# A change to a kernel

A Trainium2 kernel in raw Bass. Each change is traced through the code before it is run; then its result is given, and at the end why.

## The inputs

From the reference program:

~~~python
kernel_name = 'mk_adaln_d1_jaxref_r8_807a4a'
~~~

The reference program's inputs, by name, type and shape:

~~~text
L0_attn_x: float32 [16, 256, 128]
L0_attn_W_Q: float32 [128, 128]
L0_attn_W_K: float32 [128, 128]
L0_attn_W_V: float32 [128, 128]
L0_attn_W_O: float32 [128, 128]
L0_ffn_ln_w: float32 [128]
L0_ffn_Wg: float32 [128, 8]
L0_ffn_bg: float32 [8]
L0_ffn_W1a: float32 [8, 128, 512]
L0_ffn_b1a: float32 [8, 512]
L0_ffn_W1b: float32 [8, 128, 512]
L0_ffn_b1b: float32 [8, 512]
L0_ffn_W2: float32 [8, 512, 128]
L0_ffn_b2: float32 [8, 128]
L0_c: float32 [16, 128]
L0_wmod: float32 [128, 768]
~~~

## The kernel

This version passes the check below. Parts that the changes do not touch are left out, as marked.

~~~python
from contextlib import ExitStack
import numpy as np
import concourse.bass as bass
from concourse import mybir
F32 = mybir.dt.float32
F16 = mybir.dt.float16
BF16 = mybir.dt.bfloat16
I32 = mybir.dt.int32
U32 = mybir.dt.uint32
ALU = mybir.AluOpType
ACT = mybir.ActivationFunctionType
AX = mybir.AxisListType
P = 128
B, S, D = 16, 256, 128
H, DK = 16, 8
E, K, F = 8, 2, 512
NS = S // P
HG = 4
SLOT = P // HG
FB = F // P
TS = 256
NT = (B * S * K + E * (TS - 1)) // TS
REGION = B * S + TS
ROWS = E * REGION + TS
ROWW = D + 4
W_IDX, W_WGT = D, D + 1
NOUT = B * S * K
CHUNK = F // NS
# ... lines 29 to 32 left out
C_COS, C_SIN, C_E, C_BASE, C_TOK, C_POW, C_J = 0, 8, 16, 24, 32, 36, 40
NC32 = C_J + NT + 1
class Steps:
    def __init__(self, sem, names):
        self.sem, self.names = sem, names.split()
    def after(self, n, name):
        return times(n, len(self.names), self.names.index(name) + 1)
def times(n, k, c=0):
    m, r, unroll = n
    return m * (unroll * k) + (r * k + c)
def plus(n, by):
    m, r, unroll = n
    return m + (r + by) // unroll, (r + by) % unroll, unroll
def due(count):
    return not isinstance(count, int) or count > 0
def build(nc, x_in, wq, wk, wv, wo, ln_w, wg, bg, w1a, b1a, w1b, b1b, w2, b2, c_in, wmod, const32,
          const16, constb, dummy_in, out):
    ctx = ExitStack()
    with ctx:
        def sb(name, shape, dt=F32):
            return ctx.enter_context(nc.sbuf_tensor(name, shape, dt))
        def sem(name):
            return ctx.enter_context(nc.semaphore(name))
        def steps(name, names):
            return Steps(sem(name), names)
        mod_rows = nc.dram_tensor("mod_rows", [B, 4 * D], F32).ap()
        rows = nc.dram_tensor("expert_rows", [ROWS, ROWW], F32).ap()
        outs = nc.dram_tensor("expert_outs", [NOUT, D], F32).ap()
        c32 = sb("c32", [P, NC32])
        c16 = sb("c16", [P, 3, P], F16)
        cb = sb("cb", [P, 2, P], BF16)
        ident32 = sb("ident32", [P, P])
        ident16, before16, ones16 = c16[:, 0, :], c16[:, 1, :], c16[:, 2, :]
        mask_q, mask_k = cb[:, 0, :], cb[:, 1, :]
        wraw = sb("wraw", [P, 4, D])
        wmod_sb = sb("wmod_sb", [P, 6 * D])
        c_sb = sb("c_sb", [B, D])
        silu_c = sb("silu_c", [P, B])
        mod_sb = sb("mod_sb", [B, 4 * D])
        mod_t = sb("mod_t", [P, B])
        scale_in = sb("scale_in", [P, B])
        shift_in = sb("shift_in", [P, B])
        w_hi = sb("w_hi", [P, 4, D], F16)
        w_lo = sb("w_lo", [P, 4, D], F16)
        wg_sb = sb("wg_sb", [P, E])
        bg_sb = sb("bg_sb", [P, E])
        lnw_sb = sb("lnw_sb", [P, D])
        b1_rows = sb("b1_rows", [E * FB, 2, P])
        b1_sb = sb("b1_sb", [P, 2, E * FB])
        b2_sb = sb("b2_sb", [P, E, D])
        we_hi = sb("we_hi", [P, 3, E * F], F16)
        we_lo = sb("we_lo", [P, 3, E * F], F16)
        dummy_sb = sb("dummy_sb", [P, NS, ROWW])
        x_sb = sb("x_sb", [P, B * NS, D])
# ... lines 87 to 101 left out
        k_pad = sb("k_pad", [P, 2, H, S], F16)
# ... lines 103 to 112 left out
        gated = sb("gated", [P, NS, D])
# ... lines 114 to 118 left out
        h_s = sb("h_s", [P, NS, D])
        h_m = sb("h_m", [P, NS, D])
        square = sb("square", [P, NS, D])
# ... lines 122 to 136 left out
        filled = sb("filled", [P, E])
# ... lines 138 to 140 left out
        tok = sb("tok", [P, K, NS])
        send = sb("send", [P, 2, K, NS, ROWW])
        tab = sb("tab", [P, 8, E])
        tab_i = sb("tab_i", [P, 2, E], I32)
# ... lines 145 to 147 left out
        tile_row = sb("tile_row", [P, NT + 1], I32)
# ... lines 149 to 151 left out
        xt = sb("xt", [P, 2, 2, TS], F16)
        silu_a = sb("silu_a", [P, FB, TS])
        h32 = sb("h32", [P, FB, TS])
        hh = sb("hh", [P, 2, FB, TS], F16)
        hl = sb("hl", [P, 2, FB, TS], F16)
        yb = sb("yb", [P, 2, NS, D])
        y_sb = sb("y_sb", [P, 4, NS, D])
        gb_sb = k_pad[:, 0].rearrange("p h t -> p (h t)").bitcast(F32).rearrange("p (b d) -> p b d", d=D)
        free = we_lo[:].rearrange("p n f -> p (n f)").bitcast(F32)
# ... lines 161 to 182 stand in the diff
        pe0 = steps("pe0", "x_t proj0 proj1 t0 t1")
        vecn = steps("vecn", "stats0 stats1 aggr0 aggr1 var xhat0 xhat1")
        pooln = steps("pooln", "rstd")
        vec0 = steps("vec0", "cos0 sin0a sin0b cos1 sin1a sin1b hi0 hi1")
        act0 = steps("act0", "h32 h_hi v0 v1 khi0 khi1 w_hi ev0 ev1")
        pool0 = steps("pool0", "h_lo zero_m turn0 turn1 qlo0 klo0 qlo1 klo1 w_lo")
        rows_ready, max_ready = sem("rows_ready"), sem("max_ready")
        vec1 = steps("vec1", "m0a m1a m0b m1b")
        pe1 = steps("pe1", "ta tb")
        act1 = steps("act1", "v_aug eva evb")
        cols_ready, probs_ready, probs_used, group_saved = sem("cols_ready"), sem("probs_ready"), sem("probs_used"), sem("group_saved")
        pe3a = steps("pe3a", "o0 o1 on_t wo")
        vec3a = steps("vec3a", "rs0 on0 rs1 on1 on_lo gated")
        act3a = steps("act3a", "on_hi")
        pool3a = steps("pool3a", "resid")
        pe3b = steps("pe3b", "xn_t logits")
        vec3b = steps("vec3b", "stats0 stats1 aggr0 aggr1 var xhat0 xhat1 ms xn0 xn1 logits max0 max1 idx0 idx1 idxf chosen member gap")
        act3b = steps("act3b", "sq0 sq1 xn_t xn_hi egap")
        pool3b = steps("pool3b", "rstd scaled shifted rms xn_lo")
        pe_rank = steps("pe_rank", "ranks")
        vec_place = steps("vec_place", "rank filled den w1 at w2 pos_f pos_i copy tok tok_on")
        sent = [sem("sent0"), sem("sent1")]
        table = sem("table")
        padded = sem("padded")
        g_arrived = [sem(f"g_arrived{r}") for r in range(4)]
        named = steps("named", "number weight")
        pe_x = sem("pe_x")
        act_x = sem("act_x")
        pe_ab, act_silu, vec_h, act_hh, vec_hl = sem("pe_ab"), sem("act_silu"), sem("vec_h"), sem("act_hh"), sem("vec_hl")
        pe_y, vec_y, act_y = sem("pe_y"), sem("vec_y"), sem("act_y")
        y_sent = [sem(f"y_sent{r}") for r in range(4)]
        y_back = [sem(f"y_back{r}") for r in range(4)]
# ... lines 215 to 222 stand in the diff
            def one(i):
                iteration(number(i), *(0 <= i + n < B for n in (-3, -2, -1, 0, 1, 2, 3)))
            for i in range(-3, 5):
                one(i)
            with eng.Fori(2, (B - 3) // 2) as m:
                iteration((m, 1, 2), *[True] * 7)
# ... lines 229 to 234 stand in the diff
            regs = [eng.alloc_register(f"expert{r}") for r in range(4)]
            before = [eng.alloc_register(f"expert_before{r}") for r in range(2)]
            def read(j):
                m, r, _ = j
                if r == 0:
                    for n in range(2):
                        eng.reg_mov(before[n], regs[2 + n] if due(times(j, 1)) else 0)
                    eng.load(regs, tile_e[0:1, bass.ds(4 * m, 4)])
# ... lines 243 to 256 stand in the diff
        w1b_v = w1b.rearrange("e d (h f) -> e h d f", h=NS)
        w2_v = w2.rearrange("e (h c f) d -> e h f c d", h=NS, f=P)
# ... lines 259 to 277 stand in the diff
                    if due(pool0.after(plus(b, -2), "w_lo")):
                        sp.wait_ge(pool0.sem, pool0.after(plus(b, -2), "w_lo"))
                    sp.dma_start(wstage[:, par, 0, :], w1a_v[m, par]).then_inc(wstage_in[par], 16)
                    sp.dma_start(wstage[:, par, 1, :], w1b_v[m, par]).then_inc(wstage_in[par], 16)
                    sp.dma_start(wstage[:, par, 2, :].rearrange("p (c d) -> p c d", d=D), w2_v[m, par]).then_inc(wstage_in[par], 16)
                if s2:
                    m, par, _ = i
                    if due(pool3b.after(plus(i, -2), "shifted")):
                        sp.wait_ge(pool3b.sem, pool3b.after(plus(i, -2), "shifted"))
                    sp.dma_start(mod_b[:, par, :], mod_rows[bass.ds(times(i, 1), 1), :].broadcast_to([P, 4 * D])).then_inc(mod_in[par], 16)
                if s0:
                    b = plus(i, 2)
                    par = b[1]
                    sp.wait_ge(act0.sem, act0.after(b, "ev1"))
                    for half in range(2):
                        if due(times(plus(b, -2), H, 8 * (half + 1))):
                            sp.wait_ge(cols_ready, times(plus(b, -2), H, 8 * (half + 1)))
                        for g in range(HG):
                            at = slice(SLOT * g, SLOT * g + SLOT)
                            heads = k_pad[at, par, :, :].rearrange("p (j g) t -> p j g t", g=HG)[:, 2 * half:2 * half + 2, g, :]
                            sp.dma_start(heads, qk_t[at, par, HG + 2 * half:HG + 2 * half + 2, :]).then_inc(pad_in[half][par][g], 16)
# ... lines 299 to 312 stand in the diff
                    sp.wait_ge(pe_x, times(plus(j, -4), 1, 1))
                    sp.nop(nofuse=True)
                    sp.wait_ge(named.sem, named.after(plus(j, -4), "weight"))
                    sp.nop(nofuse=True)
                v = sp.value_load(tile_row[0:1, bass.ds(times(j, 1), 1)], min_val=0, max_val=ROWS - TS)
                sp.dma_start(g_in[:, r, :, :], rows[bass.ds(v, TS), :].rearrange("(s p) w -> p s w", p=P)).then_inc(g_arrived[r], 16)
            in_fours(sp, 0, NT, load)
            for r in range(4):
                sp.wait_ge(y_sent[r], 32 * ((NT - r + 3) // 4))
            back = outs.rearrange("(b s p k) d -> b p s k d", s=NS, p=P, k=K)
            def finish(n):
                m, r, _ = n
                if due(times(plus(n, -4), 1, 1)):
                    sp.wait_ge(pool_sum, times(plus(n, -4), 1, 1))
                sp.dma_start(y_in[:, r], back[times(n, 1)]).then_inc(y_back[r], 16)
            in_fours(sp, 0, B, finish)
            for r in range(4):
# ... lines 330 to 337 stand in the diff
            nc.gpsimd.memset(send[:], 0.0).then_inc(init_pool, 1)
            pool.wait_ge(consts_in, 16 * N_CONST)
            pool.wait_ge(init_vec, 2)
            power = c32[:, C_POW:C_POW + NS]
            def send_rows(b, n):
                s, k = n // K, n % K
                pool.wait_ge(vec_place.sem, vec_place.after(b, "tok"))
                pool.nop(nofuse=True)
                pool.indirect_dma_start(out=rows, out_offset=bass.IndirectOffsetOnAxis(ap=pos_i[:, b[1], s, k:k + 1], axis=0),
                                        in_=send[:, b[1], k, s, :], in_offset=None).then_inc(sent[b[1]], 16)
            def iteration(i, placing, routing, closing, s2, s1, s0, norm):
                bn, b0, ba, bb, bs = plus(i, 3), plus(i, 2), plus(i, -1), plus(i, -2), plus(i, -3)
                if s0:
                    pool.wait_ge(act0.sem, act0.after(b0, "h_hi"))
                    nc.gpsimd.tensor_tensor(ht_lo[:], ht32[:], ht_hi[:], ALU.subtract).then_inc(pool0.sem, 1)
                    if due(pe1.after(plus(b0, -2), "tb")):
# ... lines 354 to 356 left out
                if routing:
                    par = bb[1]
# ... lines 359 to 361 left out
                    nc.gpsimd.tensor_tensor(h_s[:], xhat3[:], mod_b[:, par, 2 * D:3 * D].unsqueeze(1).broadcast_to([P, NS, D]), ALU.mult).then_inc(pool3b.sem, 1)
# ... lines 363 to 376 left out
                    pool.wait_ge(vec3a.sem, vec3a.after(ba, "gated"))
# ... lines 378 to 392 left out
                if s0:
                    at = bass.ds(times(b0, CHUNK), CHUNK)
                    pool.wait_ge(act0.sem, act0.after(b0, "w_hi"))
# ... lines 396 to 399 left out
            def low_parts(b, s):
                slots = qk_tok[:, b[1], s].rearrange("p h (c w) -> p h c w", w=DK)
                pool.wait_ge(vec0.sem, vec0.after(b, f"hi{s}"))
                nc.gpsimd.tensor_tensor(slots[:, 0:H, 1, :], turned[:, s, 0:H], slots[:, 0:H, 0, :], ALU.subtract).then_inc(pool0.sem, 1)
                pool.wait_ge(act0.sem, act0.after(b, f"khi{s}"))
                nc.gpsimd.tensor_tensor(slots[:, H:, 2, :], turned[:, s, H:], slots[:, H:, 0, :], ALU.subtract).then_inc(pool0.sem, 1)
# ... lines 406 to 414 left out
            def scatter(j, more=True):
# ... lines 416 to 420 left out
                for s in range(NS):
                    pool.indirect_dma_start(out=outs, out_offset=bass.IndirectOffsetOnAxis(ap=number_of[:, r, s:s + 1], axis=0),
# ... lines 423 to 425 left out
            in_fours(pool, 0, NT - 2, scatter)
            scatter(tile_number(NT - 2), False)
            scatter(tile_number(NT - 1), False)
# ... lines 429 to 459 stand in the diff
                        if due(times(i, H, k - 3)):
                            act.wait_ge(probs_used, times(i, H, k - 3))
                        nc.scalar.activation(probs[:, k % 4], col_bank[k % 2][:, 0:S + P], ACT.Exp, scale=SM_SCALE).then_inc(probs_ready, 1)
# ... lines 463 to 466 left out
                    if s1:
                        if k == 2:
                            act.wait_ge(act0.sem, act0.after(b1, "v1"))
                            nc.scalar.activation(v_aug[:, b1[1], :, :, 0:DK], v_sb[:, b1[1]].rearrange("p s (h w) -> p s h w", w=DK), ACT.Copy).then_inc(act1.sem, 1)
                        if k == 9:
                            save_queries(b1, 0)
                    if s0:
                        if k == 0:
                            act.wait_ge(pe0.sem, pe0.after(b0, "x_t"))
                            at = bass.ds(times(b0, 1), 1)
                            nc.scalar.activation(ht32[:], chain_a[:, 0:S], ACT.Identity, scale=scale_in[:, at], bias=shift_in[:, at]).then_inc(act0.sem, 1)
                            nc.scalar.activation(ht_hi[:], chain_a[:, 0:S], ACT.Identity, scale=scale_in[:, at], bias=shift_in[:, at]).then_inc(act0.sem, 1)
                        if k in (3, 4):
                            t = k - 3
                            act.wait_ge(pe0.sem, pe0.after(b0, f"proj{t}"))
                            nc.scalar.activation(v_sb[:, b0[1], t, :], (chain_b, chain_a)[t][:, 2 * D:3 * D], ACT.Copy).then_inc(act0.sem, 1)
# ... lines 483 to 490 left out
                        if k in (10, 12):
# ... lines 492 to 494 left out
                            nc.scalar.activation(qk_t[:, b0[1], :, P * t:P * t + P], half.rearrange("p (j t) -> p j t", t=P), ACT.Copy).then_inc(act0.sem, 1)
                    if closing and k == 6:
                        act.wait_ge(pe3a.sem, pe3a.after(ba, "on_t"))
                        nc.scalar.activation(on_hi[:], tail_bank[:, 0:S], ACT.Copy).then_inc(act3a.sem, 1)
                    if routing:
                        if k == 6:
                            act.wait_ge(pool3b.sem, pool3b.after(bb, "shifted"))
                            for t in range(NS):
                                nc.scalar.activation(square[:, t], h_m[:, t], ACT.Square, accum_out=ssum[:, t:t + 1]).then_inc(act3b.sem, 1)
                        if k == 11:
                            act.wait_ge(pe3b.sem, pe3b.after(bb, "xn_t"))
                            nc.scalar.activation(xn_t[:], tail_bank[:, 0:S], ACT.Copy).then_inc(act3b.sem, 1)
                            if due(times((bb[0], 0, 1), 64)):
                                act.wait_ge(sent[bb[1]], times((bb[0], 0, 1), 64))
                            nc.scalar.activation(send[:, bb[1], 0, :, 0:D].bitcast(F16)[:, :, 0:D], xn[:], ACT.Copy).then_inc(act3b.sem, 1)
# ... lines 510 to 514 left out
            def save_group(b, j):
                act.wait_ge(probs_used, times(b, H, HG * (j + 1)))
                nc.scalar.activation(o_t[:, b[1], j, :], o_bank[:, 0:S], ACT.Copy).then_inc(group_saved, 1)
            def save_queries(b, half):
                act.wait_ge(pe1.sem, pe1.after(b, "t" + "ab"[half]))
# ... lines 520 to 525 stand in the diff
                if due(times(plus(j, -2), FB, FB)):
                    act.wait_ge(pe_ab, times(plus(j, -2), FB, FB))
                nc.scalar.activation(xt[:, j[1] % 2], (chain_a16, chain_b16)[j[1] % 2][:, 0:2 * TS].rearrange("p (h t) -> p h t", t=TS), ACT.Copy).then_inc(act_x, 1)
            def high(j, f):
                act.wait_ge(vec_h, times(j, FB, f + 1))
                if due(times(plus(j, -2), 1, 1)):
                    act.wait_ge(pe_y, times(plus(j, -2), 1, 1))
                nc.scalar.activation(hh[:, j[1] % 2, f], h32[:, f], ACT.Copy).then_inc(act_hh, 1)
            def weigh(j):
                r = j[1]
                if due(times((j[0], 0, 1), 32)):
# ... lines 537 to 539 left out
                for s in range(NS):
                    nc.scalar.activation(y_sb[:, r, s], yb[:, r % 2, s], ACT.Copy, scale=weight_of[:, r, s:s + 1]).then_inc(act_y, 1)
            experts = experts_of(act)
            def tile(j, more=True, finished=True):
                e = experts(j)[0]
                for f in range(FB):
                    act.wait_ge(pe_ab, times(j, FB, f + 1))
                    if due(times(plus(j, -1), FB, f + 1)):
                        act.wait_ge(vec_h, times(plus(j, -1), FB, f + 1))
                    nc.scalar.activation(silu_a[:, f], banks[f][:, 0:TS], ACT.Silu, bias=b1_sb[:, 0, bass.ds(e * FB + f, 1)]).then_inc(act_silu, 1)
# ... lines 550 to 555 left out
                high(j, FB - 1)
# ... lines 557 to 564 left out
            def store(n):
                m, r, _ = n
                act.wait_ge(vec_res, times(n, 1, 1))
                act.dma_start(out_v[times(n, 1)], res[:, r]).then_inc(out_done[r], 16)
            in_fours(act, 0, B, store)
        @block.vector
        def _(vec):
# ... lines 572 to 599 stand in the diff
                for s in range(NS):
                    nc.vector.bn_stats(st[:, s], x_sb[:, bass.ds(times(b, NS, s), 1), :].rearrange("p o d -> p (o d)")).then_inc(vecs.sem, 1)
                vec.wait_ge(vecs.sem, vecs.after(b, "stats1"))
                vec.nop(nofuse=True)
# ... lines 604 to 606 left out
                nc.vector.tensor_scalar(ve[:], mv[:, :, 1], EPS_LN, None, ALU.add).then_inc(vecs.sem, 1)
            def normed(b, vecs, pools, mv, rstd, xhat):
                vec.wait_ge(pools.sem, pools.after(b, "rstd"))
                for s in range(NS):
                    nc.vector.tensor_scalar(xhat[:, s], x_sb[:, bass.ds(times(b, NS, s), 1), :].rearrange("p o d -> p (o d)"),
                                            mv[:, s, 0:1], rstd[:, s:s + 1], ALU.subtract, ALU.mult).then_inc(vecs.sem, 1)
            def turn(b, s):
# ... lines 614 to 617 left out
                nc.vector.tensor_tensor(turn_c[:, s].rearrange("p h (u w) -> p (h u) w", w=w), halves,
                                        cos[:, s].unsqueeze(1).broadcast_to([P, 4 * H, w]), ALU.mult).then_inc(vec0.sem, 1)
                sn = sin[:, s].unsqueeze(1).broadcast_to([P, 2 * H, w])
                nc.vector.scalar_tensor_tensor(out=turn_s[:, s, :, 0:w], in0=qk[:, :, w:], scalar=-1.0, in1=sn, op0=ALU.mult, op1=ALU.mult).then_inc(vec0.sem, 1)
                nc.vector.tensor_tensor(turn_s[:, s, :, w:], qk[:, :, 0:w], sn, ALU.mult).then_inc(vec0.sem, 1)
# ... lines 623 to 644 left out
            def gate_out(b):
                m, par, _ = b
# ... lines 647 to 680 left out
            def place(b, k):
                to_send = send[:, b[1]]
                if k == 0:
                    vec.wait_ge(pe_rank.sem, pe_rank.after(b, "ranks"))
                    nc.vector.tensor_tensor(rank[:], tail_bank[:, 0:NS * E].rearrange("p (s e) -> p s e", e=E),
                                            filled[:].unsqueeze(1).broadcast_to([P, NS, E]), ALU.add).then_inc(vec_place.sem, 1)
                    vec.wait_ge(vec_place.sem, vec_place.after(b, "rank"))
                    nc.vector.tensor_tensor(filled[:], filled[:], tail_bank[:, NS * E:(NS + 1) * E], ALU.add).then_inc(vec_place.sem, 1)
                if k == 1:
                    vec.wait_ge(act3b.sem, act3b.after(b, "egap"))
                    nc.vector.tensor_scalar(den[:], egap[:], 1.0, None, ALU.add).then_inc(vec_place.sem, 1)
                if k == 3:
                    vec.wait_ge(vec_place.sem, vec_place.after(b, "den"))
                    if due(times((b[0], 0, 1), 64)):
                        vec.wait_ge(sent[b[1]], times((b[0], 0, 1), 64))
                    nc.vector.reciprocal(to_send[:, 0, :, W_WGT], den[:]).then_inc(vec_place.sem, 1)
                    nc.vector.tensor_tensor(at_e[:], chosen[:], rank[:].unsqueeze(2).broadcast_to([P, NS, K, E]), ALU.mult).then_inc(vec_place.sem, 1)
                if k == 4:
                    vec.wait_ge(vec_place.sem, vec_place.after(b, "at"))
                    nc.vector.tensor_tensor(to_send[:, 1, :, W_WGT], to_send[:, 0, :, W_WGT], egap[:], ALU.mult).then_inc(vec_place.sem, 1)
                    nc.vector.tensor_reduce(pos_f[:], at_e[:], AX.X, ALU.add).then_inc(vec_place.sem, 1)
                if k == 8:
# ... lines 703 to 705 left out
                    nc.vector.tensor_copy(to_send[:, 1, :, 0:D], to_send[:, 0, :, 0:D]).then_inc(vec_place.sem, 1)
                    nc.vector.tensor_copy(to_send[:, :, :, W_IDX].bitcast(I32), tok[:]).then_inc(vec_place.sem, 1)
                if k == 9:
                    vec.wait_ge(vec_place.sem, vec_place.after(b, "tok"))
# ... lines 710 to 715 stand in the diff
                        if k == 7:
                            place_max(b1, 0)
                    if placing:
                        place(bs, k)
# ... lines 720 to 724 left out
                    if closing:
# ... lines 726 to 728 left out
                            divide(ba, 1)
                        if k == 7:
                            low_out(ba)
                        if k == 9:
# ... lines 733 to 741 stand in the diff
                            normed(bn, vecn, pooln, mv0, rstd0, xhat0)
                    if routing:
                        if k == 0:
                            vec.wait_ge(pool3a.sem, pool3a.after(bb, "resid"))
# ... lines 746 to 749 left out
                            mean_square(bb)
                        if k == 9:
                            scale_norm(bb)
                        if k >= 13:
# ... lines 754 to 760 stand in the diff
            nc.vector.tensor_copy(tab_i[:, 0], filled[:]).then_inc(table, 1)
            vec.wait_ge(table, 1)
            nc.vector.scalar_tensor_tensor(out=tab[:, 0], in0=filled[:], scalar=float(TS - 1), in1=base, op0=ALU.add, op1=ALU.subtract).then_inc(table, 1)
            vec.wait_ge(table, 2)
            nc.vector.tensor_copy(tab_i[:, 1], tab[:, 0]).then_inc(table, 1)
            vec.wait_ge(table, 3)
            nc.vector.tensor_scalar(tab_i[:, 1], tab_i[:, 1], TS.bit_length() - 1, None, ALU.logical_shift_right).then_inc(table, 1)
            vec.wait_ge(table, 4)
            nc.vector.tensor_copy(tab[:, 1], tab_i[:, 1]).then_inc(table, 1)
            vec.wait_ge(table, 5)
            nc.vector.memset(tab[:, 2], 0.0).then_inc(table, 1)
            vec.wait_ge(table, 6)
            nc.vector.tensor_tensor_scan(tab[:, 3], tab[:, 1], tab[:, 2], 0.0, ALU.add, ALU.add).then_inc(table, 1)
            ends = tab[:, 3].unsqueeze(1).broadcast_to([P, NT + 1, E])
            vec.wait_ge(table, 7)
            nc.vector.tensor_tensor(cmp_j[:], iota_j.unsqueeze(2).broadcast_to([P, NT + 1, E]), ends, ALU.is_ge).then_inc(table, 1)
            vec.wait_ge(table, 8)
            nc.vector.tensor_reduce(tj[:, 0], cmp_j[:], AX.X, ALU.add).then_inc(table, 1)
            vec.wait_ge(table, 9)
            nc.vector.tensor_tensor(cmp_j[:], cmp_j[:], tab[:, 1].unsqueeze(1).broadcast_to([P, NT + 1, E]), ALU.mult).then_inc(table, 1)
            vec.wait_ge(table, 10)
            nc.vector.tensor_reduce(tj[:, 1], cmp_j[:], AX.X, ALU.add).then_inc(table, 1)
            vec.wait_ge(table, 11)
            nc.vector.tensor_tensor(tj[:, 2], iota_j, tj[:, 1], ALU.subtract).then_inc(table, 1)
            vec.wait_ge(table, 12)
            nc.vector.tensor_scalar(tj[:, 3], tj[:, 0], float(REGION), None, ALU.mult).then_inc(table, 1)
# ... lines 787 to 801 left out
            def tile(j, finished=True):
                e, last, before_last = experts(j)
                if finished:
                    bias_out(plus(j, -2), before_last)
                for f in range(FB):
                    vec.wait_ge(act_silu, times(j, FB, f + 1))
                    if due(times(plus(j, -1), FB, f + 1)):
                        vec.wait_ge(vec_hl, times(plus(j, -1), FB, f + 1))
                    nc.vector.scalar_tensor_tensor(out=h32[:, f], in0=banks[f][:, TS:2 * TS], scalar=b1_sb[:, 1, bass.ds(e * FB + f, 1)],
                                                   in1=silu_a[:, f], op0=ALU.add, op1=ALU.mult).then_inc(vec_h, 1)
# ... lines 812 to 814 left out
                low(j, FB - 1)
                return e, last
            def bias_out(j, e):
                vec.wait_ge(pe_y, times(j, 1, 1))
                if due(times(plus(j, -2), NS, NS)):
                    vec.wait_ge(act_y, times(plus(j, -2), NS, NS))
                y = (o_bank, tail_bank)[j[1] % 2]
                nc.vector.tensor_tensor(yb[:, j[1] % 2], y[:, 0:NS * D].rearrange("p (s d) -> p s d", d=D),
                                        b2_sb[:, bass.ds(e, 1), :].broadcast_to([P, NS, D]), ALU.add).then_inc(vec_y, 1)
# ... lines 824 to 826 left out
            e, last = tile(tile_number(NT - 1))
            bias_out(tile_number(NT - 2), last)
            bias_out(tile_number(NT - 1), e)
            vec.wait_ge(gb_in, 16)
# ... lines 831 to 841 stand in the diff
            mm = nc.tensor.matmul
            def halves(o, l_hi, l_lo, r_hi, r_lo, start=True, stop=True):
# ... lines 844 to 864 stand in the diff
                halves(o, ht_hi[:, at], ht_lo[:, at], w_hi[:, 0:3, :].rearrange("p n d -> p (n d)"), w_lo[:, 0:3, :].rearrange("p n d -> p (n d)")).then_inc(pe0.sem, 1)
            def turn_tile(b, s):
                o = (chain_a16, chain_b16)[s]
# ... lines 868 to 877 left out
            def masks(o, mask):
                diagonal = o[:, 0:4 * P].rearrange("p (c t) -> p c t", t=2 * P)[:, :, 0:P]
                return mm(diagonal, ident16, mask.unsqueeze(1).broadcast_to([P, 2, P]), start=False, stop=True, skip_group_check=True)
            def scores_by_query(b, k):
                j, par = k // HG, b[1]
                if k % 8 < HG:
                    pe.wait_ge(pad_in[k // 8][par][k % HG], times((b[0], 0, 1), 16, 16))
# ... lines 885 to 890 left out
            def scores_by_key(b, k):
                j, par = k // HG, b[1]
# ... lines 893 to 900 left out
            def values(b, k):
                g, par = k % HG, b[1]
# ... lines 903 to 906 left out
                at = slice(SLOT * g, SLOT * g + SLOT)
                mm(o_bank[at, 0:S], v_aug[:, par, 0, k, :], probs[:, k % 4, 0:S], start=True, stop=False, skip_group_check=True)
                mm(o_bank[at, P:S], v_aug[:, par, 1, k, :], probs[:, k % 4, S:], start=False, stop=True, skip_group_check=True).then_inc(probs_used, 1)
            def out_rows(b, s):
                if s == 0:
                    pe.wait_ge(group_saved, times(b, HG, HG))
                    if due(vec_place.after(plus(b, -2), "filled")):
                        pe.wait_ge(vec_place.sem, vec_place.after(plus(b, -2), "filled"))
                else:
                    pe.wait_ge(vec3a.sem, vec3a.after(b, "on0"))
                for j in range(HG):
                    t = nc.tensor.transpose(tail_bank[:, P * j:P * j + P], o_t[:, b[1], j, P * s:P * s + P], ident32[:])
                t.then_inc(pe3a.sem, 1)
            def ranks(b):
                pe.wait_ge(vec3b.sem, vec3b.after(b, "member"))
                two = member[:].rearrange("p s e -> p (s e)")
                mm(tail_bank[:, 0:2 * E], before16, two, start=True, stop=False, skip_group_check=True)
                mm(tail_bank[:, E:2 * E], ones16, member[:, 0], start=False, stop=False, skip_group_check=True)
                mm(tail_bank[:, 2 * E:3 * E], ones16, member[:, 0], start=False, stop=False, skip_group_check=True)
# ... lines 926 to 931 stand in the diff
                    if s2:
                        scores_by_key(i, k)
                        if k:
# ... lines 935 to 937 left out
                    if k == 1 and s2:
                        pe.wait_ge(vec1.sem, vec1.after(i, "m1b"))
                        if s1:
                            pe.wait_ge(act0.sem, act0.after(b1, "ev1"))
                        turn_max(i, 1)
                    if k == 9 and s1:
# ... lines 944 to 947 left out
                        pe.wait_ge(vec1.sem, vec1.after(b1, "m1a"))
# ... lines 949 to 975 left out
                    if closing:
# ... lines 977 to 985 left out
                        if k == 9:
                            pe.wait_ge(vec3a.sem, vec3a.after(ba, "on_lo"))
                            for s in range(NS):
                                at = slice(P * s, P * s + P)
# ... lines 990 to 994 left out
                                pe.wait_ge(vec3a.sem, vec3a.after(ba, "gated"))
# ... lines 996 to 1020 left out
            def hidden(j, more=True):
                e, last, _ = experts(j)
                x_hi, x_lo = xt[:, j[1] % 2, 0, :], xt[:, j[1] % 2, 1, :]
                pe.wait_ge(act_x, times(j, 1, 1))
                for f in range(FB):
                    if due(times(plus(j, -1), FB, f + 1)):
                        pe.wait_ge(vec_h, times(plus(j, -1), FB, f + 1))
                    at = bass.ds(e * F + f * P, P)
# ... lines 1029 to 1037 left out
            def project_out(j, e):
                par = j[1] % 2
# ... lines 1040 to 1043 left out
                for f in range(FB):
                    at = bass.ds(e * F + f * P, P)
# ... lines 1046 to 1052 left out
            def tile_and_last(j, more=True):
                e, last = hidden(j, more)
# ... lines 1055 to 1060 left out
def constants():
# ... lines 1062 to 1076 left out
    c16 = np.stack([np.eye(P), p[:, None] < p[None, :], np.ones((P, P))], 1).astype(np.float16)
    after = p[None, :] > p[:, None]
# ... lines 1079 to 1084 left out
def kernel(**inputs):
# ... lines 1086 to 1090 left out
    c, c16, masks, dummy = constants()
# ... lines 1092 to 1101 left out
~~~

## The check

Each version is built for the chip and then run in the instruction-level simulator with its race detector on. The run must end, and the outputs must be finite and agree with the reference within bounds. A version can fail by a data race, a semaphore race, a deadlock, NaN or inf, wrong values, a read of memory that it has not written, or a refusal by the build. The simulator fills memory that was never written with NaN and refuses most reads of bytes that still belong to an earlier tile. The race detector takes semaphore waits and drains, with what follows from them, as order. Queue order serves between TensorE's matmuls and transposes, except in the row-tile case below; on another engine it does not order a compute instruction's write after an earlier compute instruction's read, whatever the distance. It also counts as data races, when nothing orders them, two engines on one PSUM bank and 32-partition quadrant, reads included; two matmuls from different row tiles of one tiling mode into one bank and quadrant; and two Pool instructions in which different Q7 cores both read or both write the same 16 partitions, the cores being counted from each operand's start partition. A wait on an engine's compute instruction covers its earlier compute instructions. Most reads of SBUF or PSUM bytes last written under another tensor's name are refused, padding included.

## Change 1, to the kernel above

~~~diff
--- before.py
+++ after.py
@@ -161,22 +161,23 @@
         def last(start, blocks):
             return free[:, start * NS * D:(start + blocks) * NS * D]
         y_in = last(0, 8).rearrange("p (r s k d) -> p r s k d", s=NS, k=K, d=D)
-        ysum = last(8, 2).rearrange("p (r s d) -> p r s d", s=NS, d=D)
-        ygate = last(10, 2).rearrange("p (r s d) -> p r s d", s=NS, d=D)
-        res = last(12, 4).rearrange("p (r s d) -> p r s d", s=NS, d=D)
+        ysum = last(8, 4).rearrange("p (r s d) -> p r s d", s=NS, d=D)
+        ygate = last(12, 4).rearrange("p (r s d) -> p r s d", s=NS, d=D)
+        res = last(16, 4).rearrange("p (r s d) -> p r s d", s=NS, d=D)
         banks = [ctx.enter_context(nc.psum_tensor(f"bank{i}", [P, 512], F32)) for i in range(8)]
         row_bank, col_bank = banks[0:2], banks[2:4]
         o_bank, chain_a, chain_b, tail_bank = banks[4:8]
         chain_a16, chain_b16 = chain_a[:].bitcast(F16), chain_b[:].bitcast(F16)
-        consts_in = sem("consts_in")
+        c_in_sem, w_in_sem, wmod_in_sem, consts_in = sem("c_in"), sem("w_in"), sem("wmod_in"), sem("consts_in")
+        b1_in_sem, dummy_in_sem = sem("b1_in"), sem("dummy_in")
         x_in0, x_in1 = sem("x_in0"), sem("x_in1")
         moe_consts_in = sem("moe_consts_in")
         dummies_out = sem("dummies_out")
         mod_out, gb_in = sem("mod_out"), sem("gb_in")
         init_vec, init_pool = sem("init_vec"), sem("init_pool")
-        setup_pe = steps("setup_pe", "c_t w_t mod_t")
-        setup_act = steps("setup_act", "silu b1 w_hi")
-        setup_vec = steps("setup_vec", "w_lo scale shift copied abs_a abs_b sign_a sign_b sgn_a sgn_b gate_a gate_b plus1")
+        setup_pe = steps("setup_pe", "c_t w_t mod_t b1_t")
+        setup_act = steps("setup_act", "silu w_hi b1")
+        setup_vec = steps("setup_vec", "scale shift copied w_lo abs_a abs_b sign_a sign_b sgn_a sgn_b gate_a gate_b plus1")
         wstage_in = [sem("wstage_in0"), sem("wstage_in1")]
         mod_in = [sem("mod_in0"), sem("mod_in1")]
         pad_in = [[[sem(f"pad_in{h}{p}{g}") for g in range(HG)] for p in range(2)] for h in range(2)]
@@ -215,8 +216,8 @@
         pool_sum, vec_gate, vec_res = sem("pool_sum"), sem("vec_gate"), sem("vec_res")
         out_done = [sem(f"out_done{r}") for r in range(4)]
         TABLE_STEPS = 18
-        N_CONST = 14
-        N_MOE_CONST = 3
+        N_CONST = 3
+        N_MOE_CONST = 4
         def number(n):
             return n // 2, n % 2, 2
         def pipeline(eng, iteration):
@@ -229,6 +230,8 @@
                 iteration((m + 1, 0, 2), *[True] * 7)
             for i in range(B - 3, B + 3):
                 one(i)
+        def is_first(i, n):
+            return isinstance(i[0], int) and times(i, 1) == n
         def tile_number(n):
             return n // 4, n % 4, 4
         def experts_of(eng):
@@ -243,14 +246,21 @@
                 known = before + regs
                 return [eng.snap(known[2 + r - n], min_val=0, max_val=E - 1) for n in range(3)]
             return read
+        def pad_experts(eng, first):
+            ends = [eng.alloc_register(f"end{n}") for n in range(4)]
+            eng.load(ends, tab_i[0:1, 0, first:first + 4])
+            for end in ends:
+                v = eng.snap(end, min_val=0, max_val=ROWS - TS)
+                eng.dma_start(rows[bass.ds(v, TS), :].rearrange("(s p) w -> p s w", p=P), dummy_sb[:]).then_inc(padded, 16)
         def in_fours(eng, first, end, body):
             start = max(4, (first + 3) // 4 * 4)
             for n in range(first, start):
                 body((n // 4, n % 4, 4))
-            with eng.Fori(start // 4, end // 4) as m:
-                for r in range(4):
-                    body((m, r, 4))
-            for n in range(end // 4 * 4, end):
+            eights = (end - start) // 8
+            with eng.Fori(0, eights) as q:
+                for r in range(8):
+                    body((2 * q + (start // 4 + r // 4), r % 4, 4))
+            for n in range(start + 8 * eights, end):
                 body((n // 4, n % 4, 4))
         x_view = x_in.rearrange("b (s p) d -> p (b s) d", p=P)
         w1a_v = w1a.rearrange("e d (h f) -> e h d f", h=NS)
@@ -259,19 +269,28 @@
         block = ctx.enter_context(nc.Block())
         @block.sync
         def _(sp):
-            sp.dma_start(c_sb[:], c_in).then_inc(consts_in, 16)
-            sp.dma_start(ident32[:], const32[:, NC32:NC32 + P]).then_inc(consts_in, 16)
-            sp.dma_start(wmod_sb[:], wmod).then_inc(consts_in, 16)
-            sp.dma_start(c32[:], const32[:, 0:NC32]).then_inc(consts_in, 16)
+            sp.dma_start(c_sb[:], c_in).then_inc(c_in_sem, 16)
+            sp.dma_start(ident32[:], const32[:, NC32:NC32 + P]).then_inc(c_in_sem, 16)
             sp.dma_start(x_sb[:, 0:4, :], x_view[:, 0:4, :]).then_inc(x_in0, 16)
             for n, w in enumerate((wq, wk, wv, wo)):
-                sp.dma_start(wraw[:, n, :], w).then_inc(consts_in, 16)
-            sp.dma_start(c16[:], const16).then_inc(consts_in, 16)
-            sp.dma_start(cb[:], constb).then_inc(consts_in, 16)
-            sp.dma_start(wg_sb[:], wg).then_inc(consts_in, 16)
+                sp.dma_start(wraw[:, n, :], w).then_inc(w_in_sem, 16)
             sp.dma_start(x_sb[:, 4:, :], x_view[:, 4:, :]).then_inc(x_in1, 16)
-            sp.wait_ge(mod_out, 16)
+            sp.dma_start(wg_sb[:], wg).then_inc(moe_consts_in, 16)
+            sp.dma_start(lnw_sb[:], ln_w.unsqueeze(0).broadcast_to([P, D])).then_inc(moe_consts_in, 16)
+            sp.dma_start(bg_sb[:], bg.unsqueeze(0).broadcast_to([P, E])).then_inc(moe_consts_in, 16)
+            sp.dma_start(b2_sb[:], b2.unsqueeze(0).broadcast_to([P, E, D])).then_inc(moe_consts_in, 16)
+            for n, b1 in enumerate((b1a, b1b)):
+                sp.dma_start(b1_rows[:, n, :], b1.rearrange("e (c f) -> (e c) f", f=P)).then_inc(b1_in_sem, 16)
+            sp.dma_start(dummy_sb[:], dummy_in.rearrange("(s p) w -> p s w", p=P)).then_inc(dummy_in_sem, 16)
+            sp.wait_ge(init_pool, 2)
             def iteration(i, placing, routing, closing, s2, s1, s0, norm):
+                if is_first(i, -1):
+                    sp.wait_ge(setup_vec.sem, len(setup_vec.names))
+                    sp.dma_start(mod_rows, mod_sb[:]).then_inc(mod_out, 16)
+                    sp.wait_ge(dummy_in_sem, 16)
+                    sp.dma_start(rows[E * REGION:, :].rearrange("(s p) w -> p s w", p=P), dummy_sb[:]).then_inc(dummies_out, 16)
+                if is_first(i, 0):
+                    sp.wait_ge(mod_out, 16)
                 if s0:
                     b = plus(i, 2)
                     m, par, _ = b
@@ -299,14 +318,13 @@
             pipeline(sp, iteration)
             sp.wait_ge(cols_ready, B * H)
             sp.dma_start(gb_sb, mod_rows[:, 3 * D:].unsqueeze(0).broadcast_to([P, B, D])).then_inc(gb_in, 16)
-            sp.wait_ge(table, TABLE_STEPS)
-            for e in range(E):
-                v = sp.value_load(tab_i[0:1, 0, e:e + 1], min_val=0, max_val=ROWS - TS)
-                sp.dma_start(rows[bass.ds(v, TS), :].rearrange("(s p) w -> p s w", p=P), dummy_sb[:]).then_inc(padded, 16)
+            sp.wait_ge(table, 1)
+            pad_experts(sp, 0)
             sp.wait_ge(padded, 16 * E)
             sp.wait_ge(sent[0], 64 * B // 2)
             sp.wait_ge(sent[1], 64 * B // 2)
             sp.wait_ge(dummies_out, 16)
+            sp.wait_ge(table, TABLE_STEPS)
             def load(j):
                 r = j[1]
                 if due(times(plus(j, -4), 1, 1)):
@@ -330,8 +348,8 @@
                 sp.wait_ge(out_done[r], 16 * (B // 4))
         @block.gpsimd
         def _(pool):
-            nc.gpsimd.memset(k_pad[:, 0], 0.0).then_inc(init_pool, 1)
-            nc.gpsimd.memset(k_pad[:, 1], 0.0).then_inc(init_pool, 1)
+            for par in range(2):
+                nc.gpsimd.memset(k_pad[:, par].rearrange("p h t -> p (h t)").bitcast(F32), 0.0).then_inc(init_pool, 1)
             nc.gpsimd.memset(v_aug[:], 0.0).then_inc(init_pool, 1)
             pool.wait_ge(init_pool, 3)
             nc.gpsimd.memset(v_aug[:, :, :, :, DK:DK + 1], 1.0).then_inc(init_pool, 1)
@@ -429,31 +447,29 @@
             def finish(n):
                 m, r, _ = n
                 pool.wait_ge(y_back[r], times((m, 0, 1), 16, 16))
-                if due(times(plus(n, -2), 1, 1)):
-                    pool.wait_ge(vec_gate, times(plus(n, -2), 1, 1))
-                nc.gpsimd.tensor_tensor(ysum[:, r % 2], y_in[:, r, :, 0, :], y_in[:, r, :, 1, :], ALU.add).then_inc(pool_sum, 1)
+                if due(times(plus(n, -4), 1, 1)):
+                    pool.wait_ge(vec_gate, times(plus(n, -4), 1, 1))
+                nc.gpsimd.tensor_tensor(ysum[:, r], y_in[:, r, :, 0, :], y_in[:, r, :, 1, :], ALU.add).then_inc(pool_sum, 1)
             in_fours(pool, 0, B, finish)
         @block.scalar
         def _(act):
-            act.dma_start(dummy_sb[:], dummy_in.rearrange("(s p) w -> p s w", p=P)).then_inc(consts_in, 16)
-            for n, b1 in enumerate((b1a, b1b)):
-                act.dma_start(b1_rows[:, n, :], b1.rearrange("e (c f) -> (e c) f", f=P)).then_inc(consts_in, 16)
-            act.dma_start(lnw_sb[:], ln_w.unsqueeze(0).broadcast_to([P, D])).then_inc(moe_consts_in, 16)
-            act.dma_start(bg_sb[:], bg.unsqueeze(0).broadcast_to([P, E])).then_inc(moe_consts_in, 16)
-            act.dma_start(b2_sb[:], b2.unsqueeze(0).broadcast_to([P, E, D])).then_inc(moe_consts_in, 16)
+            nc.scalar.preload_act_table(ACT.Silu)
+            act.dma_start(wmod_sb[:], wmod).then_inc(wmod_in_sem, 16)
+            act.dma_start(c32[:], const32[:, 0:NC32]).then_inc(consts_in, 16)
+            act.dma_start(c16[:], const16).then_inc(consts_in, 16)
+            act.dma_start(cb[:], constb).then_inc(consts_in, 16)
             act.wait_ge(setup_pe.sem, 1)
             nc.scalar.activation(silu_c[:], banks[0][:, 0:B], ACT.Silu).then_inc(setup_act.sem, 1)
-            nc.scalar.activation(b1_sb[:], banks[0][:, E * FB:3 * E * FB].rearrange("p (n c) -> p n c", n=2), ACT.Copy).then_inc(setup_act.sem, 1)
             nc.scalar.preload_act_table(ACT.Exp)
             act.wait_ge(setup_pe.sem, 2)
             nc.scalar.activation(w_hi[:], banks[2][:].rearrange("p (n d) -> p n d", d=D), ACT.Copy).then_inc(setup_act.sem, 1)
-            act.wait_ge(setup_vec.sem, len(setup_vec.names))
-            act.dma_start(mod_rows, mod_sb[:]).then_inc(mod_out, 16)
-            act.wait_ge(consts_in, 16 * N_CONST)
-            act.dma_start(rows[E * REGION:, :].rearrange("(s p) w -> p s w", p=P), dummy_sb[:]).then_inc(dummies_out, 16)
+            act.wait_ge(setup_vec.sem, 2)
             act.wait_ge(init_pool, 4)
             def iteration(i, placing, routing, closing, s2, s1, s0, norm):
                 b0, b1, ba, bb = plus(i, 2), plus(i, 1), plus(i, -1), plus(i, -2)
+                if is_first(i, -1):
+                    act.wait_ge(setup_pe.sem, 4)
+                    nc.scalar.activation(b1_sb[:], o_bank[:, 0:2 * E * FB].rearrange("p (n c) -> p n c", n=2), ACT.Copy).then_inc(setup_act.sem, 1)
                 for k in range(H):
                     if s2:
                         act.wait_ge(cols_ready, times(i, H, k + 1))
@@ -520,6 +536,8 @@
                 nc.scalar.activation(q_max[:, b[1], 2 * half:2 * half + 2, :], chain_b16[:, 0:2 * S].rearrange("p (j t) -> p j t", t=S), ACT.Copy).then_inc(act1.sem, 1)
             pipeline(act, iteration)
             nc.scalar.preload_act_table(ACT.Silu)
+            act.wait_ge(table, 1)
+            pad_experts(act, 4)
             act.wait_ge(table, TABLE_STEPS)
             def save_x(j):
                 act.wait_ge(pe_x, times(j, 1, 1))
@@ -572,28 +590,6 @@
             nc.vector.memset(qk_tok[:], 0.0).then_inc(init_vec, 1)
             vec.wait_ge(init_vec, 1)
             nc.vector.memset(qk_tok[:, :, :, H:, 3 * DK:3 * DK + 1], 1.0).then_inc(init_vec, 1)
-            vec.wait_ge(setup_act.sem, 3)
-            nc.vector.tensor_tensor(w_lo[:], banks[2][:].rearrange("p (n d) -> p n d", d=D), w_hi[:], ALU.subtract).then_inc(setup_vec.sem, 1)
-            vec.wait_ge(setup_pe.sem, 3)
-            nc.vector.tensor_scalar(scale_in[:], banks[1][:, B:2 * B], 1.0, None, ALU.add).then_inc(setup_vec.sem, 1)
-            nc.vector.tensor_copy(shift_in[:], banks[1][:, 0:B]).then_inc(setup_vec.sem, 1)
-            nc.vector.tensor_copy(mod_sb[:], banks[3][0:B, :]).then_inc(setup_vec.sem, 1)
-            gate = mod_sb[:].rearrange("p (g d) -> p g d", d=D)
-            vec.wait_ge(setup_vec.sem, 4)
-            for n, g in ((0, 0), (1, 3)):
-                nc.vector.tensor_scalar(square[0:B, n, :], gate[:, g], -1.0, None, ALU.mult).then_inc(setup_vec.sem, 1)
-            vec.wait_ge(setup_vec.sem, 6)
-            for n, g in ((0, 0), (1, 3)):
-                nc.vector.scalar_tensor_tensor(out=gated[0:B, n, :], in0=gate[:, g], scalar=0.25, in1=square[0:B, n, :], op0=ALU.max, op1=ALU.max).then_inc(setup_vec.sem, 1)
-            for n, g in ((0, 0), (1, 3)):
-                nc.vector.tensor_scalar(h_s[0:B, n, :], gate[:, g], 0.0, 2.0, ALU.is_ge, ALU.mult).then_inc(setup_vec.sem, 1)
-            vec.wait_ge(setup_vec.sem, 10)
-            for n, g in ((0, 0), (1, 3)):
-                nc.vector.scalar_tensor_tensor(out=gate[:, g], in0=h_s[0:B, n, :], scalar=-1.0, in1=gated[0:B, n, :], op0=ALU.add, op1=ALU.mult).then_inc(setup_vec.sem, 1)
-            nc.vector.tensor_scalar(gate[:, 2], gate[:, 2], 1.0, None, ALU.add).then_inc(setup_vec.sem, 1)
-            vec.wait_ge(consts_in, 16 * N_CONST)
-            nc.vector.tensor_copy(filled[:], c32[:, C_BASE:C_BASE + E]).then_inc(init_vec, 1)
-            nc.vector.tensor_copy(tok[:].rearrange("p k s -> p (k s)"), c32[:, C_TOK:C_TOK + K * NS]).then_inc(init_vec, 1)
             cos = c32[:, C_COS:C_COS + 8].rearrange("p (s w) -> p s w", w=DK // 2)
             sin = c32[:, C_SIN:C_SIN + 8].rearrange("p (s w) -> p s w", w=DK // 2)
             def moments(b, vecs, st, mv, ve):
@@ -710,6 +706,10 @@
                     nc.vector.tensor_scalar(tok[:], tok[:], float(S * K), None, ALU.add).then_inc(vec_place.sem, 1)
             def iteration(i, placing, routing, closing, s2, s1, s0, norm):
                 bn, b0, b1, ba, bb, bs = plus(i, 3), plus(i, 2), plus(i, 1), plus(i, -1), plus(i, -2), plus(i, -3)
+                if is_first(i, -2):
+                    set_up()
+                if is_first(i, 0):
+                    vec.wait_ge(moe_consts_in, 16 * N_MOE_CONST)
                 for k in range(H):
                     if s1:
                         max_of(b1, k)
@@ -733,9 +733,9 @@
                             gate_out(ba)
                     if norm:
                         if k == 11:
-                            if isinstance(bn[0], int) and times(bn, 1) == 0:
+                            if is_first(bn, 0):
                                 vec.wait_ge(x_in0, 16)
-                            if isinstance(bn[0], int) and times(bn, 1) == 2:
+                            if is_first(bn, 2):
                                 vec.wait_ge(x_in1, 16)
                             moments(bn, vecn, st0, mv0, ve0)
                         if k == 13:
@@ -754,7 +754,29 @@
                             route(bb, k - 13)
                 if s1:
                     place_max(b1, 1)
-            vec.wait_ge(moe_consts_in, 16 * N_MOE_CONST)
+            def set_up():
+                vec.wait_ge(setup_pe.sem, 3)
+                nc.vector.tensor_scalar(scale_in[:], banks[1][:, B:2 * B], 1.0, None, ALU.add).then_inc(setup_vec.sem, 1)
+                nc.vector.tensor_copy(shift_in[:], banks[1][:, 0:B]).then_inc(setup_vec.sem, 1)
+                nc.vector.tensor_copy(mod_sb[:], banks[3][0:B, :]).then_inc(setup_vec.sem, 1)
+                vec.wait_ge(setup_act.sem, 2)
+                nc.vector.tensor_tensor(w_lo[:], banks[2][:].rearrange("p (n d) -> p n d", d=D), w_hi[:], ALU.subtract).then_inc(setup_vec.sem, 1)
+                gate = mod_sb[:].rearrange("p (g d) -> p g d", d=D)
+                vec.wait_ge(setup_vec.sem, 4)
+                for n, g in ((0, 0), (1, 3)):
+                    nc.vector.tensor_scalar(square[0:B, n, :], gate[:, g], -1.0, None, ALU.mult).then_inc(setup_vec.sem, 1)
+                vec.wait_ge(setup_vec.sem, 6)
+                for n, g in ((0, 0), (1, 3)):
+                    nc.vector.scalar_tensor_tensor(out=gated[0:B, n, :], in0=gate[:, g], scalar=0.25, in1=square[0:B, n, :], op0=ALU.max, op1=ALU.max).then_inc(setup_vec.sem, 1)
+                for n, g in ((0, 0), (1, 3)):
+                    nc.vector.tensor_scalar(h_s[0:B, n, :], gate[:, g], 0.0, 2.0, ALU.is_ge, ALU.mult).then_inc(setup_vec.sem, 1)
+                vec.wait_ge(setup_vec.sem, 10)
+                for n, g in ((0, 0), (1, 3)):
+                    nc.vector.scalar_tensor_tensor(out=gate[:, g], in0=h_s[0:B, n, :], scalar=-1.0, in1=gated[0:B, n, :], op0=ALU.add, op1=ALU.mult).then_inc(setup_vec.sem, 1)
+                nc.vector.tensor_scalar(gate[:, 2], gate[:, 2], 1.0, None, ALU.add).then_inc(setup_vec.sem, 1)
+                vec.wait_ge(consts_in, 16 * N_CONST)
+                nc.vector.tensor_copy(filled[:], c32[:, C_BASE:C_BASE + E]).then_inc(init_vec, 1)
+                nc.vector.tensor_copy(tok[:].rearrange("p k s -> p (k s)"), c32[:, C_TOK:C_TOK + K * NS]).then_inc(init_vec, 1)
             pipeline(vec, iteration)
             base, iota_j = c32[:, C_BASE:C_BASE + E], c32[:, C_J:C_J + NT + 1]
             vec.wait_ge(vec_place.sem, vec_place.after(number(B - 1), "tok_on"))
@@ -831,11 +853,11 @@
             def finish(n):
                 m, r, _ = n
                 vec.wait_ge(pool_sum, times(n, 1, 1))
-                nc.vector.tensor_tensor(ygate[:, r % 2], ysum[:, r % 2], gb_sb[:, bass.ds(times(n, 1), 1), :].broadcast_to([P, NS, D]), ALU.mult).then_inc(vec_gate, 1)
+                nc.vector.tensor_tensor(ygate[:, r], ysum[:, r], gb_sb[:, bass.ds(times(n, 1), 1), :].broadcast_to([P, NS, D]), ALU.mult).then_inc(vec_gate, 1)
                 vec.wait_ge(vec_gate, times(n, 1, 1))
                 if due(times((m, 0, 1), 16)):
                     vec.wait_ge(out_done[r], times((m, 0, 1), 16))
-                nc.vector.tensor_tensor(res[:, r], ygate[:, r % 2], x_sb[:, bass.ds(times(n, NS), NS), :], ALU.add).then_inc(vec_res, 1)
+                nc.vector.tensor_tensor(res[:, r], ygate[:, r], x_sb[:, bass.ds(times(n, NS), NS), :], ALU.add).then_inc(vec_res, 1)
             in_fours(vec, 0, B, finish)
         @block.tensor
         def _(pe):
@@ -844,21 +866,24 @@
                 mm(o, l_hi, r_hi, start=start, stop=False, skip_group_check=True)
                 mm(o, l_hi, r_lo, start=False, stop=False, skip_group_check=True)
                 return mm(o, l_lo, r_hi, start=False, stop=stop, skip_group_check=True)
-            pe.wait_ge(consts_in, 16 * N_CONST)
-            for n in range(2):
-                at = slice(E * FB * (n + 1), E * FB * (n + 2))
-                nc.tensor.transpose(banks[0][:, at], b1_rows[:, n, :], ident32[0:E * FB, 0:E * FB])
+            pe.wait_ge(c_in_sem, 32)
             nc.tensor.transpose(banks[0][:, 0:B], c_sb[:], ident32[0:B, 0:B]).then_inc(setup_pe.sem, 1)
+            pe.wait_ge(w_in_sem, 64)
             for n in range(4):
                 t = nc.tensor.transpose(banks[2][:, D * n:D * n + D], wraw[:, n, :], ident32[:])
             t.then_inc(setup_pe.sem, 1)
+            pe.wait_ge(wmod_in_sem, 16)
             pe.wait_ge(setup_act.sem, 1)
             for n in range(2):
                 mm(banks[1][:, B * n:B * n + B], wmod_sb[:, D * n:D * n + D], silu_c[:], start=(n == 0), stop=True, skip_group_check=True)
             mm(banks[3][0:B, :], silu_c[:], wmod_sb[:, 2 * D:6 * D], start=True, stop=True).then_inc(setup_pe.sem, 1)
-            pe.wait_ge(setup_vec.sem, 4)
-            pe.wait_ge(init_vec, 4)
-            pe.wait_ge(init_pool, 5)
+            pe.wait_ge(consts_in, 16 * N_CONST)
+            pe.wait_ge(init_vec, 2)
+            def turn_biases():
+                pe.wait_ge(b1_in_sem, 32)
+                for n in range(2):
+                    t = nc.tensor.transpose(o_bank[:, E * FB * n:E * FB * (n + 1)], b1_rows[:, n, :], ident32[0:E * FB, 0:E * FB])
+                t.then_inc(setup_pe.sem, 1)
             def project(b, s):
                 at = slice(P * s, P * s + P)
                 o = (chain_b, chain_a)[s][:, 0:3 * D]
@@ -926,6 +951,13 @@
                 mm(tail_bank[:, 2 * E:3 * E], ones16, member[:, 1], start=False, stop=True, skip_group_check=True).then_inc(pe_rank.sem, 1)
             def iteration(i, placing, routing, closing, s2, s1, s0, norm):
                 b0, b1, ba, bb, bs = plus(i, 2), plus(i, 1), plus(i, -1), plus(i, -2), plus(i, -3)
+                if is_first(i, -2):
+                    pe.wait_ge(setup_vec.sem, 4)
+                if is_first(i, -1):
+                    pe.wait_ge(init_pool, 5)
+                    turn_biases()
+                if is_first(i, 0):
+                    pe.wait_ge(setup_act.sem, 3)
                 for k in range(H):
                     if s1:
                         scores_by_query(b1, k)
~~~

### Trace

1. Hunks in order.
- `ysum` and `ygate` become four slots in `free`, and `res` moves. Semaphores `c_in`, `w_in`, `wmod_in`, `b1_in`, `dummy_in` are added. `setup_*` step names are reordered, with `b1_t` added.
- `N_CONST` goes 14 to 3, `N_MOE_CONST` 3 to 4.
- `is_first` and `pad_experts` are added; `in_fours` unrolls by eight.
- SP: initial loads regrouped; `mod_rows` and the dummy rows are stored at iteration -1; experts 0-3 are padded after `table` 1.
- Pool: `k_pad` zeroed as F32; `finish` uses slot r.
- ACT: fewer waits before its pipeline, biases copied from `o_bank` at -1, experts 4-7 padded.
- Vector: setup moved into `set_up()` at iteration -2; `moe_consts_in` waited at 0; `finish` uses slot r.
- PE: waits split; `turn_biases` into `o_bank` at -1.

2. Space in `free`. `we_lo` holds 3*4096 F16 per partition, or 6144 F32. A block is NS*D = 256, so there are 24 blocks. `last(16, 4)` ends at block 20. Four slots of [2,128] are 4 blocks, matching each rearrange. Blocks 16-19 lie in w2's low parts; is PE done with them? Vector runs `bias_out(tile_number(NT - 1), e)`, with `vec.wait_ge(pe_y, ...)` for the last tile, before `finish`. Pool reaches `ysum` only after `y_back`, which SP issues after every `y_sent`. Closed.

3. Slot reuse in `finish`. Pool writes `ysum[:, r]` for n after `vec_gate` reached n-3, the multiply of n-4 that read the slot. Vector rewrites `ygate[:, r]` after its own read in `res` of n-4. Queue order would not serve on this engine, but `vec.wait_ge(vec_gate, times(n, 1, 1))` of trip n-1 waits on a Vector instruction issued after that read, and a wait covers earlier ones. `res` keeps its `out_done[r]` wait. Closed.

4. `in_fours`. With end 16: start 4, eights 1, bodies 4..11 in the loop, then 12..15. r = 0 gives m = 2q+1, slot 0; r = 7 gives m = 2q+2, slot 3. With end NT = (8192+2040)//256 = 39: eights = 4, loop 4..35, then 36, 37, 38. With end 37: 4..35, then 36. The last loop trip q = 3 starts at m = 7, tile 28, and ends with tile 35. `experts_of` reloads where r % 4 is 0, now twice per trip, moving the old registers first; `due` is true for every m >= 1. Closed on values. How many registers the longer body costs is builder behaviour; no printed line shows a limit.

5. Counts. `c_in`: c_sb and ident32, 32 waited. `w_in`: four loads, 64. `wmod_in`: 16. `consts_in`: c32, c16, cb, 48. `moe_consts_in`: wg, lnw, bg, b2, 64. `b1_in`: 32. `dummy_in`: 16. Each wait asks for the full total. Closed.

6. Setup chain. PE transposes c (setup_pe 1); ACT's silu gives setup_act 1; PE transposes w (2); ACT's `w_hi` gives 2; PE's modulation matmuls give setup_pe 3. Vector in `set_up` waits for 3, writes scale, shift, copied (setup_vec 1-3), waits setup_act 2, writes `w_lo` (4). Then abs 5-6, sign 7-8, sgn 9-10, gate 11-12, plus1 13; the waits 4, 6 and 10 cover each operand. Thirteen names exist, so SP's `len(setup_vec.names)` is met. `set_up` is defined before `pipeline(vec, iteration)` calls it. Bank 2 is read by ACT, then by Vector after setup_act 2; banks 1 and 3 are read after setup_pe 3. Closed.

7. Does a setup wait go round in a circle? Vector's iteration -3 only normalises batch 0; it needs `x_in0` and Pool's rstd. Pool needs `consts_in` 48 and `init_vec` 2; both Vector memsets come before the pipeline. PE's waits before its pipeline also ask only `init_vec` 2, so not the `filled` and `tok` copies (3 and 4) in `set_up`. SP waits `init_pool` 2, met by the two `k_pad` memsets. At -2 PE waits setup_vec 4, which besides Vector's iteration -3 needs only PE's earlier work and ACT's. No circle.

8. First uses at iteration -2 (s0, b0 = 0). PE reads `w_hi`, `w_lo`: setup_vec 4 covers both, `w_hi` through Vector's setup_act wait. It also frees banks 0-3. ACT reads `scale_in`, `shift_in` after setup_vec 2. Vector's cosines in c32 follow the `consts_in` wait ending `set_up`. PE's `ident16` and masks follow `consts_in` 48. `filled` and `tok` are next read by Vector in `place`, three iterations later; the `stats1` wait in `moments` covers those copies. Closed.

9. Biases and `o_bank`. At -1 PE waits `init_pool` 5 and `b1_in`, writes `o_bank[:, 0:64]` in two 32-column transposes, setup_pe 4. ACT waits 4 and copies 64 columns into [P,2,32]. The printed writer `values` of `o_bank` is s2 work, first at 0, and PE waits setup_act 3 at its top. So neither a bank collision nor an overwrite is possible there. ACT at -1 needs PE to have ended -2, whose ACT partner work is ACT's -2. `init_pool` 5 is Pool's fifth memset, `send`, before Pool's waits for `consts_in` and `init_vec`. Later `o_bank` uses open with `start=True`. Vector and ACT read `b1_sb` long after. Closed.

10. `mod_rows`. SP stores it at -1 after all 13 steps, waits `mod_out` at 0 before the first `mod_b` load in s2. SP at -2 waits `ev1` of batch 0, which needs nothing from SP's -1. Setup scratch `square`, `gated`, `h_s` is next written from iteration 1 or 2 on, by instructions downstream of Vector's later semaphores, e.g. ACT's `square` after `shifted`. Closed.

11. New consts readers. `wg_sb`, `lnw_sb`, `bg_sb` serve routing at i >= 2; Vector waits for all 64 at 0, and PE's logits and the other engines' routing follow Vector's steps of that batch. The exact reading lines are left out. `wstage` loads are unchanged.

12. Padding. `tab_i[:, 0]` is written by the first `table` increment, and later table steps write only `tab_i[:, 1]`, so reading at `table` 1 is stable. Is `dummy_sb` loaded for ACT's stores? SP waited `dummy_in_sem` at -1, then issued the `pad_in` loads PE waits on, and `table` follows that work. Closed. Expert 7's pad ends at most at 7*4352+4096+256 = 8*REGION, so it does not meet the dummy tail; pads of different experts are disjoint, and lie past the scattered rows. SP waits `padded` 128, all eight from both queues, before loading tiles, then `TABLE_STEPS` before reading `tile_row`. Closed.

13. `k_pad` memset: 4096 F16 become 2048 F32 zeros, same tensor, contiguous, still two increments; `init_pool` stays 5 in all.

14. Forecast: no fault found. The riskiest new access is the bias transpose into `o_bank` during the pipeline, closed by PE's `pe.wait_ge(setup_act.sem, 3)` at iteration 0. What remains open is the builder's register use in the longer loops and the unprinted lines. A pass is expected.

Verdict before the run: it passes the check (chance of passing: 83 in 100).

### Result

The version passed the check.

## Why change 1 passed

A near version failed with a data race:

~~~text
RaceCondition: Single-core race (core 0)
READ(tile_row) without proper synchronization with prior op WRITE(tile_row) which is DVE instruction #1169, but this READ is only synchronized with DVE instructions through #1154.
Prior Instruction I-5622 : DVE TensorCopy wait:S[table]>=15 out=[dt.int32@tile_row_set:[[40, 128], [1, 40]]] in=[dt.float32@tj_set+160:[[200, 128], [1, 40]]]  update:S[table]++1
Current Instruction I-347 :  SP TensorLoad wait:S[dummies_out]>=16 out=[R[SP_tmp_load_tile_row_346]] in=[dt.int32@tile_row_set:[[40, 1], [1, 1]]] 
~~~

From that version to this one:

~~~diff
--- before.py
+++ after.py
@@ -325,4 +325,5 @@
             sp.wait_ge(sent[1], 64 * B // 2)
             sp.wait_ge(dummies_out, 16)
+            sp.wait_ge(table, TABLE_STEPS)
             def load(j):
                 r = j[1]
~~~

The most fragile place is SP's hand-over to the expert tiles. The change lowers SP's wait before the padding from `sp.wait_ge(table, TABLE_STEPS)` to `sp.wait_ge(table, 1)`. That is enough for `pad_experts`: it loads `tab_i[0:1, 0, first:first + 4]`, which the first `table` step writes, and of `tab_i` the printed later steps write only `tab_i[:, 1]`.

It is not enough for `load`, whose `sp.value_load(tile_row[0:1, ...])` reads what Vector writes late in the `table` chain. The re-added `sp.wait_ge(table, TABLE_STEPS)` after `sp.wait_ge(dummies_out, 16)` covers that write.

The near version lacks only this line. Its message names the pair: the DVE TensorCopy I-5622 into `tile_row`, which itself waits for `table` >= 15, and SP's TensorLoad I-347, whose printed wait is `dummies_out` >= 16. SP was synchronized with DVE only through #1154, while the write is #1169. The rule comes from the check: waits and drains make order. In the kernel before the change, the full `table` wait ahead of the padding loop protected the same load.

The `padded` wait does not replace it, since both padding queues start after `table` 1.

On a chip. No chip run of this version is shown, and a pass in the simulator leaves that open.

The trace in hindsight. The forecast was right. Step 12 decides it: it separates the `table` 1 wait for `tab_i[:, 0]` from the `TABLE_STEPS` wait before `tile_row`, the line missing from the near version. Step 14 ranks the `o_bank` transpose as riskiest, a choice the near run does not test.

One false step. Step 8 says that `filled` and `tok` are next read in `place` "three iterations later": `set_up` runs at iteration -2 and `placing` is first true at iteration 3, so it is five; the order by the `stats1` wait stands. Step 2 holds. It says "Blocks 16-19 lie in w2's low parts": `we_lo` has 24 blocks in three parts, so 8 each, and w2's part, third in the order of `wstage`, is blocks 16-23. `ysum` and `ygate` at 8-15 fill the second part, whose reads are covered by the same waits.



Step 11 rested on left-out reading lines. The pass settles step 14's doubt about registers in the longer loops.

To carry over. When a semaphore wait is lowered so that one reader can start earlier, list every later read on that engine that the old wait also covered, and check that each still has a wait reaching its own writer, as `tile_row` needed `TABLE_STEPS` here.
